# A change to a kernel

A Trainium2 kernel in Tile for eight cores. Each change is traced through the code before it is run; then its result is given, and at the end why.

## The inputs

From the reference program:

~~~python
kernel_name = 'mk_flamingo_gated_d1_seqx_r8_214b67'
~~~

The reference program's inputs, by name, type and shape, before any split over the cores:

~~~text
x: bfloat16 [32, 64, 256]
ctx_2048: bfloat16 [32, 64, 256]
g_xattn: bfloat16 [1]
g_ffn: bfloat16 [1]
L0_xattn_Wq: bfloat16 [512, 64]
L0_xattn_Wkv: bfloat16 [1024, 64]
L0_xattn_Wout: bfloat16 [64, 512]
L0_xattn_bout: bfloat16 [64]
L0_ffn_gate_w: bfloat16 [8, 256]
L0_ffn_w1: bfloat16 [8, 128, 256]
L0_ffn_w2: bfloat16 [8, 256, 128]
L0_ffn_w3: bfloat16 [8, 128, 256]
L0_ffn_ws1: bfloat16 [128, 256]
L0_ffn_ws2: bfloat16 [256, 128]
L0_ffn_ws3: bfloat16 [128, 256]
~~~

## The kernel

This version passes the check below.

~~~python
import contextlib
import concourse.bass as bass
import concourse.tile as tile
from concourse import mybir
from concourse.libnrt import PhysicalAddress
from concourse.masks import make_identity
from concourse.replica_groups import get_dma_mask_from_physical, logical_to_physical_core_id
F32 = mybir.dt.float32
BF16 = mybir.dt.bfloat16
I32 = mybir.dt.int32
ALU = mybir.AluOpType
ACTF = mybir.ActivationFunctionType
ENG = mybir.EngineType
CORES = ("core_a", "core_b", "hbm")
NB = 4
H = 8
EPS = 1e-5
SHIFT = 60.0
DEN_MIN, DEN_MAX = 1e-32, 1e37
PRE = "L0_ffn_"
def input_shard_spec():
    return {
        "x": (CORES, None, None),
        "ctx_2048": (CORES, None, None),
        PRE + "w1": (CORES, None, None),
        PRE + "w2": (CORES, None, None),
        PRE + "w3": (CORES, None, None),
        PRE + "ws1": (CORES, None),
        PRE + "ws2": (CORES, None),
        PRE + "ws3": (CORES, None),
    }
def kernel(tc, ins, outs):
    nc = tc.nc
    x, ctx = ins["x"], ins["ctx_2048"]
    wq, wkv, wout, bout = (ins["L0_xattn_" + k] for k in ("Wq", "Wkv", "Wout", "bout"))
    gate_w, w1, w2, w3 = (ins[PRE + k] for k in ("gate_w", "w1", "w2", "w3"))
    ws1, ws2, ws3 = (ins[PRE + k] for k in ("ws1", "ws2", "ws3"))
    out = outs[0]
    groups = [list(range(8))]
    with (
        tc.sbuf_pool(name="const", bufs=1) as cp,
        tc.sbuf_pool(name="work", bufs=2) as wp,
        tc.tile_pool(name="pm", bufs=4, space=bass.MemoryType.PSUM) as pm,
    ):
        attn = contextlib.ExitStack()
        psim = attn.enter_context(tc.tile_pool(name="psim", bufs=2, space=bass.MemoryType.PSUM))
        every = [cp.tile([128, 8, 256], BF16, name=f"every{t}") for t in range(2)]
        wall = cp.tile([128, 8, 912], BF16, name="wall")
        with (
            tc.collective(replica_groups=groups, shared_outs=[every[0][:], every[1][:], wall[:]], sems=3) as cc,
            tc.manual_schedule(engines={ENG.PE, ENG.Activation, ENG.DVE, ENG.SP, ENG.Pool}),
        ):
            w_sem, *o_sem = cc.sems
            x_sb = cp.tile([128, 2, 256], BF16, name="x_sb")
            ctx_sb = cp.tile([128, 2, 256], BF16, name="ctx_sb")
            ctx_sw = cp.tile([128, 2, 256], BF16, name="ctx_sw")
            wq_sb = cp.tile([128, 4, 64], BF16, name="wq_sb")
            wkv_sb = cp.tile([128, 4, 64], BF16, name="wkv_sb")
            wout_sb = cp.tile([64, H * 64], BF16, name="wout_sb")
            bo = cp.tile([128, 1], BF16, name="bo")
            g_sb = cp.tile([128, 2], BF16, name="g_sb")
            cr = ctx.rearrange("(t b) c n -> b c t n", b=2)
            wkr = wkv.rearrange("(p q) c -> q p c", q=128)
            warm = cp.tile([128, 512], BF16, name="warm")
            nc.vector.memset(warm[:], 0.0)
            nc.sync.dma_start(out=x_sb[:], in_=x.rearrange("(t b) c n -> (b c) t n", b=2))
            nc.scalar.dma_start(out=wq_sb[:], in_=wq.rearrange("(p q) c -> q p c", q=128))
            nc.sync.dma_start(out=wkv_sb[:], in_=wkr[:, 0:4])
            tbl = cp.tile([128, 1], F32, name="tbl")
            nc.vector.memset(tbl[:], 0.0)
            nc.scalar.activation(tbl[:], tbl[:], ACTF.Exp)
            nc.sync.dma_start(out=ctx_sb[:], in_=ctx.rearrange("(t b) c n -> (b c) t n", b=2))
            nc.sync.dma_start(out=ctx_sw[64:128], in_=cr[0])
            nc.sync.dma_start(out=ctx_sw[0:64], in_=cr[1])
            we_sb = cp.tile([128, 6, 128], BF16, name="we_sb")
            sg_sb = cp.tile([128, 256], BF16, name="sg_sb")
            nc.gpsimd.memset(sg_sb[:], 0.0)
            wv_z = cp.tile([128, 4, 128], BF16, name="wv_z")
            nc.gpsimd.memset(wv_z[:], 0.0)
            nc.sync.dma_start(out=we_sb[:, 0:2].rearrange("p k d -> p (k d)"), in_=w1[0])
            nc.scalar.dma_start(out=we_sb[:, 2:4].rearrange("p k d -> p (k d)"), in_=w3[0])
            nc.sync.dma_start(out=we_sb[:, 4:6], in_=w2[0].rearrange("(k d) i -> d k i", k=2))
            nc.scalar.dma_start(out=sg_sb[0:16], in_=ws1[:, :])
            nc.sync.dma_start(out=sg_sb[16:32], in_=ws3[:, :])
            nc.sync.dma_start(out=sg_sb[32:64, 0:128], in_=ws2[:, :])
            nc.sync.dma_start(out=sg_sb[64:72], in_=gate_w[:, :])
            nc.sync.dma_start(out=wout_sb[:], in_=wout[:, :])
            nc.sync.dma_start(out=g_sb[:, 0:1], in_=ins["g_xattn"][None, :].to_broadcast([128, 1]))
            for r in range(2):
                k = slice(64 * r, 64 * r + 64)
                nc.sync.dma_start(out=wv_z[k, :, k], in_=wkr[k, 4:8])
            nc.sync.dma_start(out=bo[0:64], in_=bout[:, None])
            nc.sync.dma_start(out=bo[64:128], in_=bout[:, None])
            nc.sync.dma_start(out=g_sb[:, 1:2], in_=ins["g_ffn"][None, :].to_broadcast([128, 1]))
            m_z = cp.tile([128, 2, 4, 128], BF16, name="m_z")
            mhalf = cp.tile([128, 1], F32, name="mhalf")
            nc.vector.memset(mhalf[:], -0.5)
            ident = cp.tile([128, 128], BF16, name="ident")
            make_identity(nc, ident[:])
            ctxT = cp.tile([128, 2, 2, 2, 65], BF16, name="ctxT")
            nc.gpsimd.memset(ctxT[:, :, :, :, 64:65], 1.0)
            wm_ps = pm.tile([128, 512], F32, name="wm_ps", tag="m")
            for _ in range(6):
                nc.tensor.matmul(wm_ps[:], warm[:, 0:128], warm[:], start=True, stop=True)
            def ln_tiles():
                return (wp.tile([128, 2], F32, name="mv", tag="mv"), wp.tile([128, 1], F32, name="rs", tag="rs"),
                        wp.tile([128, 6], F32, name="st", tag="st"))
            def ln_rstd(ln):
                mv, rs, st = ln
                nc.vector.bn_aggr(mv[:], st[:])
                nc.gpsimd.tensor_scalar(rs[:], mv[:, 1:2], EPS, None, ALU.add)
                nc.gpsimd.tensor_tensor(rs[:], rs[:], mhalf[:], ALU.pow)
            def ln_stats(src):
                ln = ln_tiles()
                nc.vector.bn_stats(ln[2][:], src)
                ln_rstd(ln)
                return ln
            def ln_apply(dst, src, mr, eng=nc.vector):
                eng.tensor_scalar(dst, src, mr[0][:, 0:1], mr[1][:], ALU.subtract, ALU.mult)
            xn = [cp.tile([128, 256], BF16, name=f"xn{t}") for t in range(2)]
            mr0 = ln_stats(x_sb[:, 0])
            mr1 = ln_stats(x_sb[:, 1])
            ln_apply(xn[1][:], x_sb[:, 1], mr1, nc.gpsimd)
            nc.gpsimd.memset(m_z[:], 0.0)
            a_sb = [cp.tile([128, 2, 2, 64], BF16, name=f"a_sb{q}") for q in range(2)]
            a_ps = psim.tile([128, 2, 512], F32, name="a_ps", tag="s")
            for p in range(4):
                for c in range(2):
                    for r in range(2):
                        k = slice(64 * r, 64 * r + 64)
                        nc.tensor.matmul(a_ps[64 * c:64 * c + 64, r, 64 * p:64 * p + 64], wq_sb[k, p, :], wkv_sb[k, p, :], start=True, stop=True)
            av_ps = a_ps[:, :, 0:256].rearrange("q r (p c) -> q p r c", p=4)
            nc.scalar.copy(a_sb[0][:], av_ps[:, 0:2])
            ln_apply(xn[0][:], x_sb[:, 0], mr0)
            nc.vector.tensor_copy(a_sb[1][:], av_ps[:, 2:4])
            for n in (512, 128):
                nc.tensor.matmul(wm_ps[:, 0:n], warm[:, 0:128], warm[:, 0:n], start=True, stop=True)
            x1 = cp.tile([128, 2, 256], F32, name="x1")
            rden = cp.tile([128, NB, 4, 4], F32, name="rden")
            oT = [cp.tile([128, 4, 256], BF16, name=f"oT{b}") for b in range(NB)]
            g_bf, g_ps = {}, {}
            s_t, e_t, o_t, n_t, t_t, y_t = {}, {}, {}, {}, {}, {}
            def gproj(t, q, split=False):
                ps = [pm.tile([128, 2, 256], F32, name="g_ps", tag="m") for _ in range(2)]
                dst = {(bb, k): ps[bb][:, k] for bb in range(2) for k in range(2)}
                if split:
                    first = psim.tile([128, 2, 512], F32, name="g_ps0", tag="s")
                    dst[0, 0] = first[:, 0, 0:256]
                for k in range(2):
                    for bb in range(2):
                        rows = slice(64 * bb, 64 * bb + 64)
                        nc.tensor.matmul(dst[bb, k], a_sb[q][rows, k].rearrange("q r c -> q (r c)"), xn[t][rows, :], start=True, stop=True)
                    if split:
                        g = wp.tile([128, 256], BF16, name=f"g_bf{k}", tag=f"g_bf{k}", bufs=1)
                        (nc.vector.tensor_copy if k else nc.scalar.copy)(g[:], dst[0, k])
                        g_bf.setdefault((0, q), []).append(g)
                for bb in range(2):
                    g_ps[2 * t + bb, q] = ps[bb]
            def gev(b, q, copy):
                g = wp.tile([128, 2, 256], BF16, name="g_bf", tag="g_bf", bufs=8)
                copy(g[:], g_ps.pop((b, q))[:])
                g_bf[b, q] = [g[:, 0], g[:, 1]]
            def sim(s):
                b, p = divmod(s, 4)
                t, bb = divmod(b, 2)
                g = g_bf[b, p // 2]
                s_ps = psim.tile([128, 2, 2, 256], F32, name="s_ps", tag="s")
                for jt in range(2):
                    for r in range(2):
                        rr = slice(64 * r, 64 * r + 64)
                        src = ctx_sb if bb == r else ctx_sw
                        nc.tensor.matmul(s_ps[:, r, jt], src[rr, t, 128 * jt:128 * jt + 128], g[p % 2][rr, :], start=True, stop=True)
                s_t[s] = s_ps
            def exps(s):
                e = wp.tile([128, 2, 2, 256], BF16, name="e_sb", tag="e", bufs=4)
                nc.scalar.activation(e[:], s_t.pop(s)[:], ACTF.Exp, bias=-SHIFT)
                e_t[s] = e
            def av(s):
                b = s // 4
                t, bb = divmod(b, 2)
                e = e_t.pop(s)
                o_ps = pm.tile([128, 2, 2, 65], F32, name="o_ps", tag="m")
                for it in range(2):
                    for r in range(2):
                        for jt in range(2):
                            nc.tensor.matmul(o_ps[:, it, r], e[:, r, jt, 128 * it:128 * it + 128], ctxT[:, t, jt, bb, :], start=jt == 0, stop=jt == 1)
                o_t[s] = o_ps
            def norm_a(s):
                b, p = divmod(s, 4)
                nc.vector.reciprocal(rden[:, b, p].rearrange("q (i r) -> q i r", r=2), o_t[s][:, :, :, 64])
            def norm_b(s):
                b, p = divmod(s, 4)
                rd = rden[:, b, p].rearrange("q (i r) -> q i r", r=2)
                on = wp.tile([128, 2, 2, 64], BF16, name="on", tag="on", bufs=8)
                nc.vector.tensor_tensor(on[:], o_t.pop(s)[:, :, :, 0:64], rd.unsqueeze(3).to_broadcast([128, 2, 2, 64]), ALU.mult)
                n_t[s] = on
            def trans1(s):
                t_ps = pm.tile([128, 2, 128], BF16, name="t_ps", tag="m")
                on = n_t.pop(s)
                for it in range(2):
                    nc.tensor.transpose(t_ps[:, it], on[:, it].rearrange("q r c -> q (r c)"), ident[:])
                t_t[s] = t_ps
            def tev1(s, copy):
                copy(oT[s // 4][:, s % 4].rearrange("q (i n) -> q i n", i=2), t_t.pop(s)[:])
            def trans(b, q):
                t_ps = pm.tile([128, 2, 2, 128], BF16, name="t_ps", tag="m")
                for k in range(2):
                    on = n_t.pop(4 * b + 2 * q + k)
                    for it in range(2):
                        nc.tensor.transpose(t_ps[:, k, it], on[:, it].rearrange("q r c -> q (r c)"), ident[:])
                t_t[b, q] = t_ps
            def tev(b, q):
                nc.vector.tensor_copy(oT[b][:, 2 * q:2 * q + 2], t_t.pop((b, q))[:].rearrange("q k i n -> q k (i n)"))
            def ymm(t, lo, hi, pool=None):
                if lo == 0:
                    y_t[t] = (pool or pm).tile([128, 256], F32, name="y_ps", tag="h" if pool else "m")
                for m in range(lo, hi):
                    bb, p = divmod(m, 4)
                    nc.tensor.matmul(y_t[t][:], m_z[:, bb, p, :], oT[2 * t + bb][:, p, :], start=m == 0, stop=m == 7)
            def xres(t):
                nc.vector.scalar_tensor_tensor(x1[:, t], y_t[t][:], tgb[:], x_sb[:, t], ALU.add, ALU.add)
            tg = cp.tile([128, 2], F32, name="tg")
            tgb = cp.tile([128, 1], F32, name="tgb")
            wt_sb = cp.tile([128, 4, 64], BF16, name="wt_sb")
            wown = cp.tile([128, 912], BF16, name="wown")
            wsT = cp.tile([128, 4, 128], BF16, name="wsT")
            def ctx_t(t):
                ct_ps = pm.tile([128, 2, 2, 64], BF16, name="ct_ps", tag="m")
                for jt in range(2):
                    nc.tensor.transpose(ct_ps[:, jt].rearrange("q b c -> q (b c)"), ctx_sb[:, t, 128 * jt:128 * jt + 128], ident[:])
                nc.vector.tensor_copy(ctxT[:, t, :, :, 0:64], ct_ps[:])
            def wown_t():
                tp = pm.tile([128, 912], BF16, name="tp", tag="m")
                for k in range(6):
                    nc.tensor.transpose(tp[:, 128 * k:128 * k + 128], we_sb[:, k], ident[:])
                for k in range(2):
                    nc.tensor.matmul(tp[:, 768 + 72 * k:840 + 72 * k], sg_sb[:, 128 * k:128 * k + 128], ident[:, 0:72], is_transpose=True, start=True, stop=True)
                nc.vector.tensor_copy(wown[:], tp[:])
                inc = cc.remote_dma_broadcast_einops(wall[:], wown[:], remote_sem=w_sem, repeat="R p f -> S p R f")
                cc.wait_inc(w_sem, inc, acquire=[wall[:]])
                for j in range(4):
                    o = 768 + 16 * (j // 2) + 72 * (j % 2)
                    nc.gpsimd.tensor_copy(wsT[:, j].rearrange("p (r i) -> p r i", r=8), wall[:, :, o:o + 16])
            def wt_prep():
                nc.scalar.activation(tg[:], g_sb[:], ACTF.Tanh)
                wt_ps = pm.tile([128, 4, 64], BF16, name="wt_ps", tag="m")
                for p in range(4):
                    nc.tensor.transpose(wt_ps[:, p, :], wout_sb[:, 128 * p:128 * p + 128], ident[0:64, 0:64])
                nc.vector.tensor_scalar(wt_sb[:], wt_ps[:], tg[:, 0:1], None, ALU.mult)
                nc.vector.tensor_mul(tgb[:], tg[:, 0:1], bo[:])
            def m_prep():
                m_ps = pm.tile([128, 4, 64], F32, name="m_ps", tag="m")
                for p in range(4):
                    nc.tensor.matmul(m_ps[:, p, :], wv_z[:, p, :], wt_sb[:, p, :], start=True, stop=True)
                nc.vector.tensor_copy(m_z[:, 0, :, 0:64], m_ps[:])
                nc.gpsimd.tensor_copy(m_z[:, 1, :, 64:128], m_z[:, 0, :, 0:64])
            def wsl(e, j):
                if e < 8:
                    return wall[:, e, 128 * j:128 * j + 128]
                return wsT[:, j]
            def w2sl(e):
                return wall[:, e, 512:768] if e < 8 else wall[:, :, 800:832]
            o_sb = [cp.tile([128, 256], BF16, name=f"o_sb{t}") for t in range(2)]
            o_rd = [cp.tile([128, 256], BF16, name=f"o_rd{t}") for t in range(2)]
            class Moe:
                def __init__(m, t):
                    m.t = t
                    m.xn2 = cp.tile([128, 256], BF16, name=f"xn2_{t}")
                    m.xT = cp.tile([128, 2, 128], BF16, name=f"xT_{t}")
                    m.comb = cp.tile([128, 8], BF16, name=f"comb_{t}")
                    m.gall = cp.tile([128, 9, 128], BF16, name=f"gall_{t}")
                    m.pr = cp.tile([128, 9, 128], BF16, name=f"pr_{t}")
                    m.cbs = cp.tile([128, 8, 128], BF16, name=f"cbs_{t}")
                    m.h, m.c, m.h3 = {}, {}, {}
                    tile = lambda n, w: cp.tile([128, w], F32, name=f"{n}_{m.t}")
                    m.top, m.nmx, m.ex, m.sm, m.mask, m.th, m.dn = (tile(n, w) for n, w in (
                        ("top", 8), ("nmx", 1), ("ex", 8), ("sm", 1), ("mask", 8), ("tht", 8), ("dn", 8)))
                def stats(m):
                    m.mr = ln = ln_tiles()
                    nc.vector.bn_stats(ln[2][:], x1[:, m.t])
                    yield
                    ln_rstd(ln)
                    yield
                def xnorm(m):
                    ln_apply(m.xn2[:], x1[:, m.t], m.mr, nc.vector if m.t else nc.gpsimd)
                def xtr(m):
                    m.xt = pm.tile([128, 2, 128], BF16, name="xt_ps", tag="m")
                    for k in range(2):
                        nc.tensor.transpose(m.xt[:, k], m.xn2[:, 128 * k:128 * k + 128], ident[:])
                def xtev(m):
                    nc.vector.tensor_copy(m.xT[:], m.xt[:])
                def logits(m):
                    m.lg = pm.tile([128, 8], F32, name="lg_ps", tag="m")
                    for k in range(2):
                        nc.tensor.matmul(m.lg[:], m.xT[:, k], wown[:, 832 + 72 * k:840 + 72 * k], start=k == 0, stop=k == 1)
                def gate_a(m):
                    nc.vector.max(m.top[:], m.lg[:])
                    yield
                    nc.vector.tensor_scalar(m.nmx[:], m.top[:, 0:1], -0.5, None, ALU.mult)
                    yield
                    nc.vector.tensor_scalar(m.mask[:], m.lg[:], m.top[:, 1:2], None, ALU.is_ge)
                    yield
                def gate_act(m):
                    nc.scalar.activation(m.th[:], m.lg[:], ACTF.Tanh, bias=m.nmx[:], scale=0.5)
                def gate_b(m):
                    nc.vector.tensor_scalar(m.dn[:], m.th[:], -1.0, 1.0, ALU.mult, ALU.add)
                    yield
                    nc.vector.reciprocal(m.dn[:], m.dn[:])
                    yield
                    nc.vector.scalar_tensor_tensor(m.ex[:], m.th[:], 1.0, m.dn[:], ALU.add, ALU.mult, accum_out=m.sm[:])
                    yield
                    nc.vector.reciprocal(m.sm[:], m.sm[:])
                    yield
                    nc.vector.scalar_tensor_tensor(m.comb[:], m.ex[:], m.sm[:], m.mask[:], ALU.mult, ALU.mult)
                    yield
                def hmm(m, e0):
                    m.h[e0] = ptail.tile([128, 2, 2, 128], F32, name="hh", tag="h")
                    for e in range(2 if e0 < 8 else 1):
                        for i in range(2):
                            for k in range(2):
                                nc.tensor.matmul(m.h[e0][:, i, e], wsl(e0 + e, 2 * i + k), m.xT[:, k], start=k == 0, stop=k == 1)
                def silu(m, e0):
                    n = 2 if e0 < 8 else 1
                    nc.scalar.activation(m.pr[:, e0:e0 + n], m.h[e0][:, 0, 0:n], ACTF.Silu)
                def prod(m, e0):
                    n = 2 if e0 < 8 else 1
                    dst = m.pr if e0 < 8 else m.gall
                    nc.vector.tensor_mul(dst[:, e0:e0 + n], m.pr[:, e0:e0 + n], m.h[e0][:, 1, 0:n])
                def hev(m, e0):
                    m.h3[e0] = cp.tile([128, 2, 128], BF16, name=f"h3_{m.t}_{e0}")
                    nc.scalar.copy(m.h3[e0][:], m.h[e0][:, 1])
                def prod_sb(m, e0):
                    nc.gpsimd.tensor_mul(m.pr[:, e0:e0 + 2], m.pr[:, e0:e0 + 2], m.h3[e0][:])
                def cbmm(m, e0, n):
                    cb = pm.tile([128, n, 128], F32, name="cb", tag="m")
                    for e in range(n):
                        nc.tensor.matmul(cb[:, e], m.comb[:, e0 + e:e0 + e + 1].to_broadcast([128, 128]), ident[:], start=True, stop=True)
                    m.c[e0] = cb
                def cbev(m, e0, n):
                    nc.scalar.copy(m.cbs[:, e0:e0 + n], m.c[e0][:])
                def gmul(m, eng, e0, n, psum=False):
                    eng.tensor_mul(m.gall[:, e0:e0 + n], m.pr[:, e0:e0 + n], m.c[e0][:] if psum else m.cbs[:, e0:e0 + n])
                def fmm(m, experts, first=False, last=False):
                    if first:
                        m.f = pm.tile([128, 256], F32, name="f_ps", tag="m")
                    for i, e in enumerate(experts):
                        nc.tensor.matmul(m.f[:], m.gall[:, e], w2sl(e), start=first and i == 0, stop=last and e == experts[-1])
                def fin_split(m):
                    v = cp.tile([128, 256], F32, name="fin_v")
                    nc.scalar.activation(v[:], m.f[:], ACTF.Identity, scale=tg[:, 1:2])
                    nc.gpsimd.tensor_tensor(o_sb[m.t][:], v[:], x1[:, m.t], ALU.add)
                def fin(m, dst=None):
                    nc.vector.scalar_tensor_tensor((dst or o_sb)[m.t][:], m.f[:], tg[:, 1:2], x1[:, m.t], ALU.mult, ALU.add)
            f0, f1 = Moe(0), Moe(1)
            cok = cp.tile([128, 64], F32, name="cok")
            cnt = cp.tile([128, 1], F32, name="cnt")
            cntb = cp.tile([128, 1], BF16, name="cntb")
            flag = cp.tile([128, 1], I32, name="flag")
            def check_a():
                r = rden[:].rearrange("q a b c -> q (a b c)")
                nc.vector.tensor_scalar(cok[:], r, 1.0 / DEN_MAX, None, ALU.is_ge)
                yield
                nc.vector.scalar_tensor_tensor(cok[:], r, 1.0 / DEN_MIN, cok[:], ALU.is_le, ALU.mult, accum_out=cnt[:])
                yield
                nc.vector.tensor_copy(cntb[:], cnt[:])
                yield
            def check_b():
                n_ps = pm.tile([128, 1], F32, name="n_ps", tag="m")
                nc.tensor.matmul(n_ps[:], cntb[:].to_broadcast([128, 128]), ctxT[:, 0, 0, 0, 64:65], start=True, stop=True)
                nc.vector.tensor_scalar(flag[:], n_ps[:], 128 * 64 - 0.5, None, ALU.is_lt)
            def redo():
                for b in range(NB):
                    t, bb = divmod(b, 2)
                    for p in range(4):
                        g = g_bf[b, p // 2][p % 2]
                        on = wp.tile([128, 2, 2, 64], BF16, name="on2", tag="on2")
                        for it in range(2):
                            for r in range(2):
                                rr = slice(64 * r, 64 * r + 64)
                                src = ctx_sb if bb == r else ctx_sw
                                s2 = pm.tile([128, 256], F32, name="s2", tag="m")
                                nc.tensor.matmul(s2[:], g[rr, 128 * it:128 * it + 128], src[rr, t, :], start=True, stop=True)
                                nm = wp.tile([128, 1], F32, name="nm", tag="nm")
                                nc.vector.reduce_max(nm[:], s2[:], axis=mybir.AxisListType.X)
                                nc.vector.tensor_scalar(nm[:], nm[:], -1.0, None, ALU.mult)
                                e2 = wp.tile([128, 256], BF16, name="e2", tag="e2")
                                nc.scalar.activation(e2[:], s2[:], ACTF.Exp, bias=nm[:])
                                et_ps = pm.tile([128, 2, 128], BF16, name="et_ps", tag="m")
                                for jt in range(2):
                                    nc.tensor.transpose(et_ps[:, jt], e2[:, 128 * jt:128 * jt + 128], ident[:])
                                et = wp.tile([128, 2, 128], BF16, name="et", tag="et")
                                nc.vector.tensor_copy(et[:], et_ps[:])
                                o2 = pm.tile([128, 65], F32, name="o2", tag="m")
                                for jt in range(2):
                                    nc.tensor.matmul(o2[:], et[:, jt], ctxT[:, t, jt, bb, :], start=jt == 0, stop=jt == 1)
                                rd = wp.tile([128, 1], F32, name="rd2", tag="rd2")
                                nc.vector.reciprocal(rd[:], o2[:, 64:65])
                                nc.vector.tensor_scalar(on[:, it, r], o2[:, 0:64], rd[:], None, ALU.mult)
                        n_t[4 * b + p] = on
                        if p % 2:
                            trans(b, p // 2)
                            tev(b, p // 2)
                eps = wp.tile([128, 1], F32, name="eps", tag="eps")
                nc.vector.memset(eps[:], EPS)
                for m in (f0, f1):
                    ymm(m.t, 0, 8)
                    xres(m.t)
                    m.mr = mv, rs, st = ln_tiles()
                    nc.vector.bn_stats(st[:], x1[:, m.t])
                    nc.vector.bn_aggr(mv[:], st[:])
                    nc.scalar.activation(rs[:], mv[:, 1:2], ACTF.Sqrt, bias=eps[:])
                    nc.vector.reciprocal(rs[:], rs[:])
                    ln_apply(m.xn2[:], x1[:, m.t], m.mr)
                    m.xtr()
                    m.xtev()
                    m.logits()
                    list(m.gate_a())
                    m.gate_act()
                    list(m.gate_b())
                    for e0 in (0, 4):
                        m.cbmm(e0, 4)
                        m.cbev(e0, 4)
                    for e0 in range(0, 9, 2):
                        m.hmm(e0)
                        m.silu(e0)
                        m.prod(e0)
                        if e0 < 8:
                            m.gmul(nc.vector, e0, 2)
                    m.fmm(list(range(9)), first=True, last=True)
                    m.fin(o_rd)
            V, A = nc.vector.tensor_copy, nc.scalar.copy
            gproj(0, 0, True)
            gev(1, 0, A)
            sim(0)
            exps(0)
            gproj(0, 1)
            ctx_t(0)
            gev(0, 1, V)
            after_sim = {
                1: [lambda: gev(1, 1, V)], 4: [lambda: gproj(1, 0)], 5: [m_prep], 6: [lambda: gproj(1, 1)],
                10: [lambda: ymm(0, 6, 8), lambda: xres(0), lambda: list(f0.stats()), f0.xnorm],             }
            after_av = {
                2: [wown_t], 3: [lambda: ctx_t(1), wt_prep], 4: [lambda: gev(2, 0, A), lambda: gev(3, 0, V)],
                6: [lambda: gev(2, 1, A), lambda: gev(3, 1, V)],
                7: [lambda: ymm(0, 0, 2)], 8: [lambda: ymm(0, 2, 4)], 9: [lambda: ymm(0, 4, 6)],
            }
            fill = {}
            tpair = {5: 0, 7: 1, 8: 2, 9: 3, 12: 4, 14: 5, 15: 6}
            for s in range(16):
                if s + 1 < 16:
                    sim(s + 1)
                for f in after_sim.get(s, ()):
                    f()
                if s + 1 < 16:
                    exps(s + 1)
                if s > 0:
                    av(s - 1)
                    norm_a(s - 1)
                for f in after_av.get(s, ()):
                    f()
                if s in tpair:
                    trans(*divmod(tpair[s], 2))
                if s > 0:
                    norm_b(s - 1)
                if s == 14:
                    f0.xtr()
                    f0.xtev()
                if s in tpair and s < 15:
                    tev(*divmod(tpair[s], 2))
                for f in fill.get(s, ()):
                    f()
            attn.close()
            ptail = attn.enter_context(tc.tile_pool(name="ptail", bufs=4, space=bass.MemoryType.PSUM))
            nc.scalar.activation(tbl[:], tbl[:], ACTF.Silu)
            av(15)
            f0.logits()
            ymm(1, 0, 4, ptail)
            norm_a(15)
            trans1(14)
            ga0 = f0.gate_a()
            next(ga0)
            norm_b(15)
            next(ga0)
            tev1(14, A)
            f0.gate_act()
            f0.hmm(0)
            tev(3, 0)
            next(ga0)
            trans1(15)
            tev1(15, V)
            f0.silu(0)
            f0.hev(0)
            f0.prod_sb(0)
            ymm(1, 4, 8)
            gate = f0.gate_b()
            next(gate)
            next(gate)
            xres(1)
            next(gate)
            f0.hmm(2)
            f0.silu(2)
            st1 = f1.stats()
            next(st1)
            next(gate)
            next(st1)
            next(gate)
            f0.hmm(4)
            f0.silu(4)
            f0.prod(2)
            f0.hmm(6)
            f0.cbmm(0, 4)
            f0.cbev(0, 4)
            f0.silu(6)
            f0.prod(4)
            f0.hmm(8)
            f0.silu(8)
            f0.cbmm(4, 4)
            f0.cbev(4, 4)
            f1.xnorm()
            f0.gmul(nc.vector, 0, 4)
            f1.xtr()
            f0.gmul(nc.gpsimd, 4, 2)
            f1.xtev()
            f0.prod(6)
            f0.gmul(nc.gpsimd, 6, 2)
            f0.fmm([0, 1, 2, 3], first=True)
            f1.logits()
            ga1 = f1.gate_a()
            next(ga1)
            f0.prod(8)
            next(ga1)
            next(ga1)
            f1.gate_act()
            f1.hmm(8)
            f1.hmm(0)
            f1.silu(8)
            f1.silu(0)
            f1.hev(0)
            f1.prod_sb(0)
            gate, chk = f1.gate_b(), check_a()
            next(gate)
            next(chk)
            next(gate)
            next(chk)
            next(gate)
            next(chk)
            next(gate)
            f1.prod(8)
            next(gate)
            f1.hmm(2)
            f1.silu(2)
            f1.hev(2)
            f1.prod_sb(2)
            f0.fmm([4, 5, 6, 7, 8], last=True)
            f0.fin_split()
            f1.hmm(4)
            f1.silu(4)
            f1.prod(4)
            f1.cbmm(0, 4)
            f1.cbev(0, 4)
            check_b()
            f1.hmm(6)
            f1.silu(6)
            f1.gmul(nc.vector, 0, 4)
            f1.cbmm(4, 2)
            f1.cbmm(6, 2)
            f1.prod(6)
            f1.fmm([8, 0, 1, 2, 3], first=True)
            f1.gmul(nc.vector, 4, 2, True)
            f1.gmul(nc.vector, 6, 2, True)
            f1.fmm([4, 5, 6, 7], last=True)
            f1.fin()
            bad = nc.values_load(flag[0:1, 0:1], engines=(ENG.PE, ENG.Activation, ENG.DVE, ENG.Pool, ENG.SP), min_val=0, max_val=1)
            ov = out.rearrange("(r t b) c n -> (b c) r t n", r=8, t=2)
            def mask_to_0(logical):
                return get_dma_mask_from_physical(
                    logical_to_physical_core_id(logical), logical_to_physical_core_id(logical - logical % 8))
            def gather(src):
                for arm in tc.SwitchCoreId([ENG.Pool, ENG.SP], n=128):
                    rank = arm.logical % 8
                    if rank == 0:
                        total = sum(bin(mask_to_0(arm.logical + r)).count("1") for r in range(1, 8))
                        for t in range(2):
                            nc.sync.dma_start(out=ov[:, 0, t], in_=src[t][:])
                            cc.wait_inc(o_sem[t], total, acquire=[every[t][:]])
                            nc.sync.dma_start(out=ov[:, 1:8, t], in_=every[t][:, 1:8])
                    else:
                        dst = PhysicalAddress.from_phys(logical_to_physical_core_id(arm.logical - rank))
                        for t in range(2):
                            cc.remote_dma(every[t][:, rank], src[t][:], remote_sem=o_sem[t],
                                          pid=dst.pnc, routing_id=dst.rid, dma_engine_mask=mask_to_0(arm.logical))
            with tc.If(bad > 0, preferred_fallthrough_block=False) as cmp:
                redo()
                gather(o_rd)
            with cmp.Else():
                gather(o_sb)
            attn.close()
~~~

## The check

Each version is built for the chip and then run in the instruction-level simulator with its race detector on. The run must end, and the outputs must be finite and agree with the reference within bounds. A version can fail by a data race, a semaphore race, a deadlock, NaN or inf, wrong values, a read of memory that it has not written, or a refusal by the build. The simulator fills memory that was never written with NaN and refuses most reads of bytes that still belong to an earlier tile. Tile gives a tile its slot at its first write; tiles of one tag take their slots in the order in which the code first writes them, while other ready work may be reordered; a deadlock over slots is found when the kernel is built.

## Change 1, to the kernel above

~~~diff
--- before.py
+++ after.py
@@ -80,19 +80,19 @@
             nc.sync.dma_start(out=we_sb[:, 0:2].rearrange("p k d -> p (k d)"), in_=w1[0])
             nc.scalar.dma_start(out=we_sb[:, 2:4].rearrange("p k d -> p (k d)"), in_=w3[0])
             nc.sync.dma_start(out=we_sb[:, 4:6], in_=w2[0].rearrange("(k d) i -> d k i", k=2))
+            nc.scalar.dma_start(out=g_sb[:, 0:1], in_=ins["g_xattn"][None, :].to_broadcast([128, 1]))
+            nc.scalar.dma_start(out=g_sb[:, 1:2], in_=ins["g_ffn"][None, :].to_broadcast([128, 1]))
             nc.scalar.dma_start(out=sg_sb[0:16], in_=ws1[:, :])
             nc.sync.dma_start(out=sg_sb[16:32], in_=ws3[:, :])
             nc.sync.dma_start(out=sg_sb[32:64, 0:128], in_=ws2[:, :])
             nc.sync.dma_start(out=sg_sb[64:72], in_=gate_w[:, :])
             nc.sync.dma_start(out=wout_sb[:], in_=wout[:, :])
-            nc.sync.dma_start(out=g_sb[:, 0:1], in_=ins["g_xattn"][None, :].to_broadcast([128, 1]))
             for r in range(2):
                 k = slice(64 * r, 64 * r + 64)
                 nc.sync.dma_start(out=wv_z[k, :, k], in_=wkr[k, 4:8])
             nc.sync.dma_start(out=bo[0:64], in_=bout[:, None])
             nc.sync.dma_start(out=bo[64:128], in_=bout[:, None])
-            nc.sync.dma_start(out=g_sb[:, 1:2], in_=ins["g_ffn"][None, :].to_broadcast([128, 1]))
-            m_z = cp.tile([128, 2, 4, 128], BF16, name="m_z")
+            m_sb = cp.tile([128, 4, 64], BF16, name="m_sb")
             mhalf = cp.tile([128, 1], F32, name="mhalf")
             nc.vector.memset(mhalf[:], -0.5)
             ident = cp.tile([128, 128], BF16, name="ident")
@@ -121,7 +121,8 @@
             mr0 = ln_stats(x_sb[:, 0])
             mr1 = ln_stats(x_sb[:, 1])
             ln_apply(xn[1][:], x_sb[:, 1], mr1, nc.gpsimd)
-            nc.gpsimd.memset(m_z[:], 0.0)
+            tg = cp.tile([128, 2], F32, name="tg")
+            nc.scalar.activation(tg[:], g_sb[:], ACTF.Tanh)
             a_sb = [cp.tile([128, 2, 2, 64], BF16, name=f"a_sb{q}") for q in range(2)]
             a_ps = psim.tile([128, 2, 512], F32, name="a_ps", tag="s")
             for p in range(4):
@@ -203,23 +204,25 @@
             def tev1(s, copy):
                 copy(oT[s // 4][:, s % 4].rearrange("q (i n) -> q i n", i=2), t_t.pop(s)[:])
             def trans(b, q):
-                t_ps = pm.tile([128, 2, 2, 128], BF16, name="t_ps", tag="m")
+                t_ps = [pm.tile([128, 2, 2, 64], BF16, name="t_ps", tag="m") for _ in range(2)]
                 for k in range(2):
                     on = n_t.pop(4 * b + 2 * q + k)
                     for it in range(2):
-                        nc.tensor.transpose(t_ps[:, k, it], on[:, it].rearrange("q r c -> q (r c)"), ident[:])
+                        for hf in range(2):
+                            rows = slice(64 * hf, 64 * hf + 64)
+                            nc.tensor.matmul(t_ps[hf][:, k, it], on[rows, it].rearrange("q r c -> q (r c)"), ident[rows, rows], is_transpose=True, start=True, stop=True)
                 t_t[b, q] = t_ps
             def tev(b, q):
-                nc.vector.tensor_copy(oT[b][:, 2 * q:2 * q + 2], t_t.pop((b, q))[:].rearrange("q k i n -> q k (i n)"))
+                for hf, t_ps in enumerate(t_t.pop((b, q))):
+                    nc.vector.tensor_copy(oT[b][:, 2 * q:2 * q + 2].rearrange("q k (i h n) -> q k i h n", i=2, h=2)[:, :, :, hf], t_ps[:])
             def ymm(t, lo, hi, pool=None):
                 if lo == 0:
                     y_t[t] = (pool or pm).tile([128, 256], F32, name="y_ps", tag="h" if pool else "m")
-                for m in range(lo, hi):
-                    bb, p = divmod(m, 4)
-                    nc.tensor.matmul(y_t[t][:], m_z[:, bb, p, :], oT[2 * t + bb][:, p, :], start=m == 0, stop=m == 7)
+                for p in range(lo, hi):
+                    for bb in range(2):
+                        nc.tensor.matmul(y_t[t][64 * bb:64 * bb + 64, :], m_sb[:, p, :], oT[2 * t + bb][:, p, :], start=p == 0, stop=p == 3)
             def xres(t):
                 nc.vector.scalar_tensor_tensor(x1[:, t], y_t[t][:], tgb[:], x_sb[:, t], ALU.add, ALU.add)
-            tg = cp.tile([128, 2], F32, name="tg")
             tgb = cp.tile([128, 1], F32, name="tgb")
             wt_sb = cp.tile([128, 4, 64], BF16, name="wt_sb")
             wown = cp.tile([128, 912], BF16, name="wown")
@@ -242,7 +245,6 @@
                     o = 768 + 16 * (j // 2) + 72 * (j % 2)
                     nc.gpsimd.tensor_copy(wsT[:, j].rearrange("p (r i) -> p r i", r=8), wall[:, :, o:o + 16])
             def wt_prep():
-                nc.scalar.activation(tg[:], g_sb[:], ACTF.Tanh)
                 wt_ps = pm.tile([128, 4, 64], BF16, name="wt_ps", tag="m")
                 for p in range(4):
                     nc.tensor.transpose(wt_ps[:, p, :], wout_sb[:, 128 * p:128 * p + 128], ident[0:64, 0:64])
@@ -252,8 +254,7 @@
                 m_ps = pm.tile([128, 4, 64], F32, name="m_ps", tag="m")
                 for p in range(4):
                     nc.tensor.matmul(m_ps[:, p, :], wv_z[:, p, :], wt_sb[:, p, :], start=True, stop=True)
-                nc.vector.tensor_copy(m_z[:, 0, :, 0:64], m_ps[:])
-                nc.gpsimd.tensor_copy(m_z[:, 1, :, 64:128], m_z[:, 0, :, 0:64])
+                nc.vector.tensor_copy(m_sb[:], m_ps[:])
             def wsl(e, j):
                 if e < 8:
                     return wall[:, e, 128 * j:128 * j + 128]
@@ -403,7 +404,7 @@
                 eps = wp.tile([128, 1], F32, name="eps", tag="eps")
                 nc.vector.memset(eps[:], EPS)
                 for m in (f0, f1):
-                    ymm(m.t, 0, 8)
+                    ymm(m.t, 0, 4)
                     xres(m.t)
                     m.mr = mv, rs, st = ln_tiles()
                     nc.vector.bn_stats(st[:], x1[:, m.t])
@@ -438,17 +439,18 @@
             gev(0, 1, V)
             after_sim = {
                 1: [lambda: gev(1, 1, V)], 4: [lambda: gproj(1, 0)], 5: [m_prep], 6: [lambda: gproj(1, 1)],
-                10: [lambda: ymm(0, 6, 8), lambda: xres(0), lambda: list(f0.stats()), f0.xnorm],             }
+            }
             after_av = {
                 2: [wown_t], 3: [lambda: ctx_t(1), wt_prep], 4: [lambda: gev(2, 0, A), lambda: gev(3, 0, V)],
                 6: [lambda: gev(2, 1, A), lambda: gev(3, 1, V)],
-                7: [lambda: ymm(0, 0, 2)], 8: [lambda: ymm(0, 2, 4)], 9: [lambda: ymm(0, 4, 6)],
+                10: [lambda: ymm(0, 0, 4), lambda: xres(0), lambda: list(f0.stats()), f0.xnorm],
             }
-            fill = {}
             tpair = {5: 0, 7: 1, 8: 2, 9: 3, 12: 4, 14: 5, 15: 6}
             for s in range(16):
                 if s + 1 < 16:
                     sim(s + 1)
+                if s in tpair:
+                    trans(*divmod(tpair[s], 2))
                 for f in after_sim.get(s, ()):
                     f()
                 if s + 1 < 16:
@@ -458,23 +460,18 @@
                     norm_a(s - 1)
                 for f in after_av.get(s, ()):
                     f()
-                if s in tpair:
-                    trans(*divmod(tpair[s], 2))
+                if s in tpair and s < 15:
+                    tev(*divmod(tpair[s], 2))
                 if s > 0:
                     norm_b(s - 1)
                 if s == 14:
                     f0.xtr()
                     f0.xtev()
-                if s in tpair and s < 15:
-                    tev(*divmod(tpair[s], 2))
-                for f in fill.get(s, ()):
-                    f()
             attn.close()
             ptail = attn.enter_context(tc.tile_pool(name="ptail", bufs=4, space=bass.MemoryType.PSUM))
             nc.scalar.activation(tbl[:], tbl[:], ACTF.Silu)
             av(15)
             f0.logits()
-            ymm(1, 0, 4, ptail)
             norm_a(15)
             trans1(14)
             ga0 = f0.gate_a()
@@ -486,12 +483,13 @@
             f0.hmm(0)
             tev(3, 0)
             next(ga0)
+            ymm(1, 0, 2, ptail)
             trans1(15)
             tev1(15, V)
             f0.silu(0)
             f0.hev(0)
             f0.prod_sb(0)
-            ymm(1, 4, 8)
+            ymm(1, 2, 4)
             gate = f0.gate_b()
             next(gate)
             next(gate)
~~~

### Trace

1. Hunks in diff order:
   - The two `g_sb` DMAs move to `nc.scalar`. `m_z` becomes `m_sb` [128,4,64] BF16.
   - The memset of `m_z` goes. `tg` and its Tanh move up to the layer-norm section.
   - `trans` writes two `t_ps` tiles of tag "m" (pool `pm`, 4 slots) with K=64 transposes, and `tev` makes two copies.
   - `ymm` now counts p from 0 to 3 and writes two 64-partition halves of `y_ps`.
   - The Tanh leaves `wt_prep`. `m_prep` makes one copy.
   - `redo` calls `ymm(m.t, 0, 4)`.
   - `ymm(0, ...)`, `xres(0)` and the f0 stats move to `after_av[10]`. `fill` goes.
   - `trans` moves before the exps, and `tev` before `norm_b`.
   - In the tail, `ymm(1, 0, 2, ptail)` follows `tev(3, 0)`, and `ymm(1, 2, 4)` follows `tev1(15, V)`.

2. `g_sb` and `tg`. Both columns are still written by DMA before `nc.scalar.activation(tg[:], g_sb[:], ACTF.Tanh)` in code order, so Tile's wait covers the read. The ACT stream issues those DMAs ahead of the Tanh, so it does not wait on something queued behind itself. `tg` is one const tile, written once; `wt_prep`, `fin` and `fin_split` read it later under that name. The old write in `wt_prep` is gone, so `tgb` and `wt_sb` take the early value, which is the same number.

3. `m_sb`: who writes it, and is any `m_z` left? `nc.vector.tensor_copy(m_sb[:], m_ps[:])` fills all 128x4x64, with matching shapes, at s=5. The only reader is `ymm`, first at s=10. The removed memset and Pool copy served `m_z` alone, and no printed line names it any more. The zero padding is no longer needed because each half has its own output partitions.

4. `ymm` geometry. lhsT is `m_sb[:, p, :]` [128,64], rhs is `oT[2t+bb][:, p, :]` [128,256], and the output is `y_t[t][64*bb:64*bb+64, :]` [64,256] F32, 1 KiB in one bank. Trips: p=0, bb=0 start; p=0, bb=1 start; p=1 and p=2 accumulate; p=3 stops both. Does the start for bb=1 clear the bits of bb=0's open group? The Trainium skill's PSUM page puts the zero region at the bank times the quadrants written: bb=0 writes quadrants 0-1 and bb=1 writes 2-3, so the groups are independent. Both use the same full row tile with different column tiles, which that page permits in one bank on disjoint partitions. Values: the old output rows 0-63 took `m_z[:, 0, p, 0:64]` with bb=0 and rows 64-127 the copy with bb=1; the new sum is the same.

5. `trans` geometry. lhsT `on[rows, it]` flattens to [64,128], rhs is `ident[rows, rows]` [64,64], and the output is [128,64] BF16. Both operands start at partition 0 for hf=0 and at 64 for hf=1. The diagonal block of the identity is a 64x64 identity. Outputs start at multiples of 128 bytes with even runs, so two-element words are aligned. Could the row tiles at 0 and 64 collide in one bank? The PSUM page warns that different row tiles must not write one bank at once. Here hf selects `t_ps[hf]`, a separate tile, and PSUM tiles are padded to a bank; the two row tiles therefore write different banks.

6. `tev`. The destination view `"q k (i h n) -> q k i h n"` with i=2, h=2, n=64, taken at hf, is [128,2,2,64] and starts at column 128·i+64·hf. The source is [128,2,2,64] over k, it. Query row 64·hf+n of block `it` lands at 128·it+64·hf+n, the old position. Over hf 0 and 1 all 256 columns are written.

7. Is `n_t` filled before the earlier `trans`? At step s, `norm_b` has run through s-2. s=5 takes 0,1; s=7 takes 2,3; s=8 takes 4,5; s=9 takes 6,7 (`norm_b(7)` ran at s=8); s=12 takes 8,9; s=14 takes 10,11; s=15 takes 12,13 (`norm_b(13)` at s=14). Each key exists. Tag "on" has 8 slots and never more than about six live tiles.

8. `oT` before `ymm`. Block 0 needs pairs 0-3, and the last `tev` is at s=9, before s=10. In the tail, `ymm(1, 0, 2)` reads p=0,1 of blocks 2 and 3: `tev` of pair 4 at s=12 and `tev(3, 0)` just before it. `ymm(1, 2, 4)` reads pair 5, written at s=14, and both `tev1` results. All written.

9. Tag "m" slots in the loop.
   - s=5: two `t_ps`, `m_ps`, then `o_ps` of `av(4)`: four, and `m_ps` is released by its own copy.
   - s=7, 8, 9 and 12: two `t_ps` and one `o_ps`.
   - s=10: `o_ps` and `y_ps`; `xres(0)` releases the latter.
   - s=14: `tev` and `norm_b` release all three before `xtr`.

   At s=6 the four-slot limit holds as well: two `g_ps` and one `o_ps`.

10. The tail has one more live tile than before. After s=15, the two `t_ps` of pair 6 stay live until `tev(3, 0)`. `av(15)` takes a third slot and `f0.logits()` a fourth. Then `trans1(14)` asks for a fifth, where the old code had exactly four. Does this lock? PE stops at `trans1(14)`. DVE still has `norm_a(15)` (needs `av(15)`, already issued), the max of `lg` (needs `logits`, already issued) and `norm_b(15)`, the last reader of `o_ps` 15. None of these depends on `trans1(14)` or later PE work. `norm_b(15)` therefore frees a slot and PE goes on. The stall costs time and makes no cycle. `trans1(15)` then gets a slot from `tev(3, 0)` or `tev1(14, A)`; both precede it and wait only on earlier PE work.

11. Tag "h" in `ptail`: hh0 now comes before `y_ps`, then hh2 and hh4 make four. hh6 takes hh0's slot, last read by `hev(0)`; hh8 takes `y_ps`'s, last read by `xres(1)`, or hh2's. All those readers come earlier in code.

12. `xres(0)` and f0 stats at s=10: DVE waits for `ymm`, which PE issues after `av(9)`. That chain needs nothing behind the DVE wait. The `mv`, `rs` and `st` tags reuse slots whose readers, the two `ln_apply` calls, are long past. `xn2` is ready for `xtr` at s=14.

13. `redo`: `trans` there follows `s2`, `et_ps` and `o2`, all read by then, so two slots are available; `tev` follows at once. `ymm(m.t, 0, 4)` covers all p.

14. Weighing: the riskiest new access is the fifth "m" tile at `trans1(14)`, closed by `norm_b(15)` standing on DVE with no need of it. Next is the pair of open groups in one `y_ps` bank, closed by the quadrant split. No race, unwritten read or value change was found, so a pass is expected.

Verdict before the run: it passes the check (chance of passing: 83 in 100).

### Result

The version passed the check.

## Why change 1 passed

A near version read memory that it had not written, or went out of bounds:

~~~text
concourse.bass_interp.WorkerFailure: Worker process crashed during simulation: 1 (exit code 1), 2 (exit code 1), 3 (exit code 1), 4 (exit code 1), 5 (exit code 1), 6 (exit code 1), 7 (exit code 1), 8 (exit code 1)
Worker 1 raised RuntimeError: Attempt to read data for sbuf tensor oT3_217 (id: 42) accessed memory that's uninitialized
(The other workers' errors are in this exception's `raised`, and on stderr.)
~~~

From that version to this one:

~~~diff
--- before.py
+++ after.py
@@ -473,5 +473,4 @@
             av(15)
             f0.logits()
-            ymm(1, 0, 2, ptail)
             norm_a(15)
             trans1(14)
@@ -485,4 +484,5 @@
             tev(3, 0)
             next(ga0)
+            ymm(1, 0, 2, ptail)
             trans1(15)
             tev1(15, V)
~~~

The easiest place to break was the split of `ymm`. It used to run block-major: `ymm(1, 0, 4, ptail)` took m = 0 to 3, all bb = 0, so it read only `oT[2]`. The new loop runs `for p in range(lo, hi)` outside and both bb inside, so `ymm(1, 0, 2, ptail)` reads columns p = 0, 1 of `oT[2]` and of `oT[3]`.

Those parts of `oT[3]` come from pair 6, transposed at s = 15. The loop skips its copy (`if s in tpair and s < 15`), so they are first written by `tev(3, 0)` in the tail. Here `ymm(1, 0, 2, ptail)` stands after that call, and `ymm(1, 2, 4)` after `tev1(14, A)` and `tev1(15, V)`, the writers of p = 2, 3.

The near version had the call right after `f0.logits()`, ahead of `tev(3, 0)`. Its run stopped with a read of `oT3_217` that is "uninitialized". The deciding rule comes from code and message: a read placed in code before the first write gets no dependence on that later write. In the kernel before the change the early position was safe because no `oT[3]` column was read there.

On a chip. No chip run of this version is shown, and a pass in the simulator leaves that open.

The trace in hindsight. The trace forecast the pass. Step 8 decided it: it lists pair 4 at s=12 and `tev(3, 0)` as the writers behind `ymm(1, 0, 2)`, and pair 5 plus both `tev1` calls behind `ymm(1, 2, 4)`. This is the place the near version got wrong. Step 14 ranked the fifth "m" tile higher; the pass shows that it built without a slot deadlock, as step 10 argued through `norm_b(15)`. Recounted: four "m" slots are taken before `trans1(14)` (two `t_ps`, `o_ps`, `lg`), against three in the old code. The pass also settles in the simulator the two open groups in one `y_ps` bank of step 4. Two wordings are false, though neither moves the verdict. In step 8, "Block 0 needs pairs 0-3" should name t = 0: `ymm(0, 0, 4)` reads `oT[0]` from pairs 0 and 1 and `oT[1]` from pairs 2 and 3. In step 12, the `ln_apply` calls read `mv` and `rs`, while `st` is last read by `bn_aggr`, which is also long past.

To carry over. When an accumulation loop's order changes from block-major to column-major, list again for each partial call which columns of which buffers it reads, and check that the first write of those columns stands before that call in the code.
